# A change to a kernel

A Trainium2 kernel in raw Bass. Each change is traced through the code before it is run; then its result is given, and at the end why.

## The kernel

This version passes the check below. Parts that the changes do not touch are left out, as marked.

~~~python
from contextlib import ExitStack
import numpy as np
import concourse.bass as bass
from concourse import mybir
F32 = mybir.dt.float32
BF16 = mybir.dt.bfloat16
U32 = mybir.dt.uint32
I32 = mybir.dt.int32
U8 = mybir.dt.uint8
ALU = mybir.AluOpType
ACT = mybir.ActivationFunctionType
AX = mybir.AxisListType
P = 128
BATCH, SEQ, D = 32, 64, 256
TOK = BATCH * SEQ
NT = TOK // P
# ... lines 17 to 19 left out
NE, TOPK = 8, 2
F0 = 1024
M1 = 512
GT = TOPK * NT + NE - 1
PH, PKEYS, PDK = 8, 64, 128
PE_N = PKEYS * PKEYS
# ... lines 26 to 30 left out
NC, G2, SUB = PE_N // P, 2 * P, 16
# ... lines 32 to 42 left out
        self.sem, self.n = sem, 0
    def up(self):
        self.n += 1
        return self.sem, 1
class Space:
    pass
def bcast(a, names, shape, /, **sizes):
    return a.rearrange(names, **sizes).to_broadcast(shape)
def memory(nc, root):
    m = Space()
    def sb(name, shape, dt=F32):
# ... lines 54 to 61 stand in the diff
    m.iota8 = sb("iota8", [P, NT, NE])
    m.iotag = sb("iotag", [P, GT, NE])
    m.b1c = sb("b1c", [P, NE, F0 // P])
    m.m1c = sb("m1c", [P, NE, M1 // P])
    m.m2c = sb("m2c", [P, NE, M1 // P])
    m.ybias = sb("ybias", [P, NE, D])
    m.cond1 = sb("cond1", [COND + 2, BATCH])
    m.gg1 = sb("gg1", [COND + 2, NE])
    m.rw = sb("rw", [P, KD, NE])
    m.wgw = sb("wgw", [P, KD, NE])
# ... lines 72 to 74 left out
    m.gate = sb("gate", [P, NT, TOPK])
    m.slots = sb("slots", [P, TOPK, NT], U32)
# ... lines 77 to 84 left out
    m.tokens4 = sb("tokens4", [P, 4 * D])
    m.weights = sb("weights", [P, NE * REG])
    m.hmask = sb("hmask", [P, 8, 1])
    mask4 = sb("mask4", [P, SEQ // 4], U32)
    m.mask4, m.mask8 = mask4, mask4[:, :].bitcast(U8)
    m.mneg = sb("mneg", [P, 1, SEQ])
    m.valid = sb("valid", [P, 3])
    m.mx = sb("mx", [P, 2, HEADS])
    m.nmx = sb("nmx", [P, 2, HEADS])
    m.rsum = sb("rsum", [P, 2, HEADS])
    m.rinv = sb("rinv", [P, 2, HEADS])
    m.ssq = sb("ssq", [P, NT])
    m.rms = sb("rms", [P, NT])
# ... lines 98 to 104 stand in the diff
    m.idx8 = sb("idx8", [P, NT, 8], U32)
    m.ntile = sb("ntile", [P, NE])
    m.upto_e = sb("upto_e", [P, NE])
    m.base_e = sb("base_e", [P, NE])
    m.thr = sb("thr", [P, NE, 16])
    m.sums = sb("sums", [P, NT, NE])
    m.slot_r = sb("slot_r", [P, TOPK, NT])
    m.slot_t = sb("slot_t", [P, TOPK, NT])
    m.slot_f = sb("slot_f", [P, TOPK, NT])
    m.te = sb("te", [P, GT, NE])
# ... lines 115 to 121 stand in the diff
        def carve(*shape):
            nonlocal at
            n = int(np.prod(shape))
            piece, at = m.weights[:, at:at + n], at + n
            if len(shape) == 1:
                return piece
            names = " ".join(f"d{j}" for j in range(len(shape)))
            return piece.rearrange(f"p ({names}) -> p {names}", **{f"d{j}": shape[j] for j in range(len(shape))})
        return carve
    carve = carver((NE - NA) * REG)
# ... lines 132 to 138 left out
    m.prb = [carve(HEADS, SEQ), by_head(m.tokens4[:, :])]
# ... lines 140 to 145 left out
    m.gmod = m.tokens4[:, 0:2 * D].rearrange("p (n d) -> p n d", n=2)
    m.xnt = m.tokens4[:, 2 * D:].rearrange("p (n c t) -> p n c t", n=2, c=KD)
# ... lines 148 to 151 left out
    m.rows_hot = [m.hs[k][:, :].bitcast(BF16).rearrange("p (i j) -> p i j", j=P) for k in range(TOPK)]
    m.tiles_hot = [m.ht[k][:, 0:3 * NT * GT // 2].bitcast(BF16).rearrange("p (m i j) -> p m i j", m=3, j=GT) for k in range(TOPK)]
# ... lines 154 to 157 left out
    m.hid = carve(NC, G2)
    m.hidf = m.hid.rearrange("p c t -> p (c t)")
# ... lines 160 to 163 left out
    m.up = carve(NC, D)
    m.wkey = carve(KD, 2 * PH * PKEYS)
    m.xnT = carve(KD, TOK)
    m.placed = carve(P * SUB // 2).bitcast(BF16).rearrange("p (t a) -> p t a", t=SUB)
    m.iota_hi = m.iotag[:, :, :].rearrange("p j e -> p (j e)")[:, 0:NC * SUB // 2].bitcast(BF16).rearrange("p (a t) -> p a t", t=SUB)
    m.iota_lo = m.iotap[:, 0:P // 2].bitcast(BF16)
    attf = m.att[:, :, :].rearrange("p n d -> p (n d)")
    m.lo, m.hi, m.hw = [], [], []
    for n in range(2):
        o = n * 2048
# ... lines 174 to 180 stand in the diff
    m.w16 = s0[:, 512:640]
    m.j16 = s0[:, 640:768].bitcast(U32)
    m.packs = s1[:, 0:384]
    m.di = s1[:, 384:512].bitcast(BF16).rearrange("p (s m h) -> p s m h", s=2, m=16)
    m.key_f = s1[:, 512:768]
    m.i1h = s1[:, 768:832].bitcast(BF16)
    m.i2h = s1[:, 832:896].bitcast(BF16)
    m.q_h = s1[:, 896:960].bitcast(BF16)
    m.cand = m.ybias_f[:, 0:432].rearrange("p (h j) -> p h j", h=PH)
    m.cand2 = m.ybias_f[:, 432:864].rearrange("p (h j) -> p h j", h=PH)
# ... lines 191 to 195 left out
    m.prod2 = m.rest.bitcast(BF16).rearrange("p (m n) -> p m n", m=16)
# ... lines 197 to 199 left out
    m.wpart = [m.xg[1 + n][:, 0:P * 3 // 2].bitcast(BF16).rearrange("p (a n) -> p a n", a=3) for n in range(2)]
# ... lines 201 to 205 left out
consts hmask_ready vbd_zero iotax_ready
ld_wq ld_wkvo ld_xt0 ld_xt1 ld_mask ld_x ld_small ld_w0 ld_w1 ld_rows ld_bias ld_keys ld_down ld_up
qk_proj qk_copied kbd_made v_proj v_copied scored masked nmx_ready exps_done rsum_read probs_ready
turned_p pts_copied weighed ots_copied out_proj att_kept squared
ssq_scaled sqrt_done ones_set cond_wide mod_done att_modulated att_turned xnt_copied logits_done
score_ready summed counted placed rows_ready inverse_summed slots_ready tiles_ready inverse_ready gate_diff gate_exp gate_ready
ld_first0 ld_first1 ld_first2 ld_second0 ld_second1 ld_second2 ld_second3
ld_xg0 ld_xg1 ld_xg2 st_ys0 st_ys1
x_turned xgt_copied h_done bcol_ready h_gelu y_done ys_ready
ld_mix0 ld_mix1 ld_mix2 ld_mix3 ld_mix4 ld_mix5 ld_mix6 ld_mix7 mixed
# ... lines 216 to 222 stand in the diff
    return {n: root.enter_context(nc.semaphore(n)) for n in SEMAPHORES}
def constants_pool(e, m, s, own):
    e.memset(m.ident[:, :], 0.0).then_inc(*own.up())
    e.wait_ge(own.sem, own.n)
    e.affine_select(out=m.ident[:, :], in_=m.ident[:, :], compare_op=ALU.not_equal,
                    fill=1.0, base=0, pattern=[[-1, P]], channel_multiplier=1)
    e.memset(m.ones[:, :], 1.0).then_inc(*own.up())
    e.wait_ge(own.sem, own.n)
    e.affine_select(out=m.lower[:, :], in_=m.ones[:, :], compare_op=ALU.is_gt,
                    fill=0.0, base=0, pattern=[[1, P]], channel_multiplier=-1)
# ... lines 233 to 255 left out
def loads_sp(e, m, s, io):
# ... lines 257 to 265 left out
    e.dma_start(m.x_sb[:, :, :], io["x"].rearrange("(n p) d -> p n d", p=P)).then_inc(s["ld_x"], 16)
    small = 0
    for dst, src in ((m.rw[:, :, :], rows(io["routerT"])), (m.wgw[:, :, :], rows(io["wg_W"])),
# ... lines 269 to 272 left out
                     (m.ybias[:, :, :], bcast(io["b2"], "(a e) d -> a e d", [P, NE, D], a=1)),
# ... lines 274 to 287 left out
def attention_pe(e, m, s):
    banks, ident = m.banks, m.ident
# ... lines 290 to 297 left out
    def queries_keys(g, part):
        w, c = (m.wq, m.wk)[part // KD], part % KD
        b = projection_bank("qk_copied", 4 * g + part + 1)
        if part == 0:
# ... lines 302 to 304 left out
        if g == 0 and part == KD:
# ... lines 306 to 355 left out
    for part in range(4):
        queries_keys(0, part)
# ... lines 358 to 360 left out
    for part in range(3):
        queries_keys(1, part)
# ... lines 363 to 376 left out
def attention_dve(e, m, s, own):
    banks = m.banks
    e.wait_ge(s["ld_mask"], 32)
    e.tensor_scalar(m.mneg[:, 0, :], m.mask8, -BIG, None, ALU.mult)
    e.tensor_scalar(m.scm[0][:, 0, :], m.mask8, -1.0, 1.0, ALU.mult, ALU.add).then_inc(*own.up())
# ... lines 382 to 386 left out
    e.tensor_tensor(m.valid[:, 2:3], m.valid[:, 0:1], m.valid[:, 1:2], ALU.mult).then_inc(*own.up())
    e.wait_ge(own.sem, own.n)
    e.wait_ge(s["hmask_ready"], 1)
    def keys(i):
# ... lines 391 to 394 left out
        for bb in range(2):
            t0 = tl + bb * SEQ
            for c in range(KD):
                q = e.tensor_tensor(m.kbd[bb][:, c, :, :], m.kt[g % 2][:, c:c + 1, t0:t0 + SEQ].to_broadcast([P, 8, SEQ]),
                                    m.hmask[:, :, :].to_broadcast([P, 8, SEQ]), ALU.mult)
        q.then_inc(s["kbd_made"], 1)
    def values(i):
        for bb in range(2):
# ... lines 403 to 409 left out
            for par in range(2):
                half = slice(par * SEQ, (par + 1) * SEQ)
                q = e.tensor_copy(m.vbd[i % 3][bb][half, :, par * DH:(par + 1) * DH],
                                  banks[half, vb, 0:P].rearrange("p (h d) -> p h d", h=8))
# ... lines 414 to 427 left out
    def exponents(i):
# ... lines 429 to 432 left out
        e.tensor_tensor(m.scm[n], banks[:, B_S:B_S + 2, :].rearrange("p a (h t) -> p (a h) t", h=8),
                        m.mneg[:, :, :].to_broadcast([P, HEADS, SEQ]), ALU.add).then_inc(s["masked"], 1)
# ... lines 435 to 437 left out
        e.tensor_scalar(m.nmx[:, n, :], m.mx[:, n, :], -(DH ** -0.5), None, ALU.mult).then_inc(s["nmx_ready"], 1)
# ... lines 439 to 443 left out
    def normalise(i):
# ... lines 445 to 448 left out
        e.tensor_scalar(m.rinv[:, n, :], m.rinv[:, n, :], m.valid[:, 2:3], None, ALU.mult).then_inc(*own.up())
        e.wait_ge(own.sem, own.n)
        e.tensor_tensor(m.prb[n], m.prb[n], bcast(m.rinv[:, n, :], "p (h o) -> p h o", [P, HEADS, SEQ], o=1),
                        ALU.mult).then_inc(s["probs_ready"], 1)
# ... lines 453 to 473 left out
def attention_act(e, m, s, own):
    banks = m.banks
    turn = 0
    def take_projection(g, part):
        dst, c = (m.qt, m.kt)[part // KD], part % KD
        e.wait_ge(s["qk_proj"], 4 * g + part + 1)
        if g >= 2 and part == 0:
            e.wait_ge(s["scored"], 4 * (g - 2) + 4)
        e.copy(dst[g % 2][:, c, :], banks[:, PROJ[turn % 2], :]).then_inc(s["qk_copied"], 1)
# ... lines 483 to 492 left out
    def take_turned(i):
# ... lines 494 to 496 left out
        e.copy(m.pts[:, 0:4, :].rearrange("p h t -> p (h t)"), banks[:, B_T, :])
        e.copy(m.pts[:, 4:8, :].rearrange("p h t -> p (h t)"), banks[:, B_T + 1, :]).then_inc(s["pts_copied"], 1)
# ... lines 499 to 503 left out
    for part in range(4):
        turn += 1
        take_projection(0, part)
    turn += 4
    exponentials(0)
    for part in range(3):
        turn += 1
        take_projection(1, part)
# ... lines 512 to 523 left out
def scale_sums_dve(e, s, dst, src, eps, own):
    e.tensor_scalar(dst, src, 1.0 / D, eps, ALU.mult, ALU.add).then_inc(s["ssq_scaled"], 1)
# ... lines 526 to 533 left out
    banks = m.banks
# ... lines 535 to 564 left out
def modulation_dve(e, m, s, own):
    banks = m.banks
# ... lines 567 to 573 left out
    for i in range(NT):
        n = i % 2
        e.wait_ge(s["mod_done"], i + 1)
        e.scalar_tensor_tensor(m.gmod[:, n, :], banks[:, n, D:2 * D], 1.0, m.rsbc[:, :], ALU.add, ALU.mult).then_inc(*own.up())
        e.wait_ge(own.sem, own.n)
        e.scalar_tensor_tensor(m.att[:, i, :], m.att[:, i, :], m.rms[:, i:i + 1], m.gmod[:, n, :],
                               ALU.mult, ALU.mult).then_inc(*own.up())
        e.wait_ge(own.sem, own.n)
        e.tensor_tensor(m.att[:, i, :], m.att[:, i, :], banks[:, n, 0:D], ALU.add).then_inc(s["att_modulated"], 1)
    e.wait_ge(s["logits_done"], NT)
    e.tensor_copy(m.logit[:, :, :].rearrange("p a b -> p (a b)"), banks[:, 4, 0:NT * NE]).then_inc(s["score_ready"], 1)
def modulation_act(e, m, s, own):
    def widen(i):
# ... lines 587 to 589 left out
        e.copy(m.condx[0:COND + 1, n, :].rearrange("p (b s) -> p b s", b=2),
               bcast(m.silu1[:, 2 * i:2 * i + 2], "p (b s) -> p b s", [COND + 1, 2, SEQ], s=1)).then_inc(s["cond_wide"], 1)
# ... lines 592 to 598 left out
    for i in range(NT):
# ... lines 600 to 605 left out
        e.copy(m.xnt[:, n, :, :].rearrange("p c t -> p (c t)"), m.banks[:, 2 + n, 0:2 * P]).then_inc(s["xnt_copied"], 1)
# ... lines 607 to 610 left out
def route_dve(e, m, s, r, own):
    banks, score = m.banks, m.logit
# ... lines 613 to 622 left out
    for k in range(TOPK):
        q = e.tensor_tensor(m.onehot[:, k, :, :], m.iota8[:, :, :], m.idx8[:, :, k:k + 1].to_broadcast([P, NT, NE]), ALU.is_equal)
    q.then_inc(*own.up())
    e.wait_ge(own.sem, own.n)
    e.tensor_tensor(m.both[:, :, :], m.onehot[:, 0, :, :], m.onehot[:, 1, :, :], ALU.add).then_inc(*own.up())
    e.wait_ge(own.sem, own.n)
    src = m.both[:, :, :]
    for w, dst in zip((1, 2, 4, 8), (m.before[:, :, :], m.sums[:, :, :]) * 2):
        e.tensor_copy(dst[:, 0:w, :], src[:, 0:w, :])
        e.tensor_tensor(dst[:, w:, :], src[:, w:, :], src[:, 0:NT - w, :], ALU.add).then_inc(*own.up())
# ... lines 633 to 636 left out
    e.tensor_tensor(m.thr[:, :, :], bcast(banks[:, 5, 0:NE], "p (a o) -> p a o", [P, NE, 16], o=1), m.iota16[:, :, :],
                    ALU.is_gt).then_inc(*own.up())
    e.wait_ge(own.sem, own.n)
    e.tensor_reduce(m.ntile[:, :], m.thr[:, :, :], AX.X, ALU.add).then_inc(*own.up())
    e.wait_ge(own.sem, own.n)
    src = m.ntile[:, :]
    for w, dst in zip((1, 2, 4), (m.upto_e[:, :], m.base_e[:, :], m.upto_e[:, :])):
        e.tensor_copy(dst[:, 0:w], src[:, 0:w])
        e.tensor_tensor(dst[:, w:], src[:, w:], src[:, 0:NE - w], ALU.add).then_inc(*own.up())
# ... lines 646 to 649 left out
    e.tensor_tensor(m.te[:, :, :], m.iotag[:, :, :], bcast(m.upto_e[:, :], "p (o a) -> p o a", [P, GT, NE], o=1),
# ... lines 651 to 654 left out
    e.scalar_tensor_tensor(m.sums[:, :, :], bcast(m.base_e[:, :], "p (o a) -> p o a", [P, NT, NE], o=1), float(P),
                           banks[:, 4, 0:NT * NE].rearrange("p (n k) -> p n k", k=NE), ALU.mult, ALU.add).then_inc(*own.up())
    placed = own.n
    e.wait_ge(own.sem, tiles_past)
    e.tensor_reduce(m.te_f[:, :], m.te[:, :, :], AX.X, ALU.add).then_inc(*own.up())
    tiles_counted = own.n
    e.wait_ge(own.sem, placed)
    for k in range(TOPK):
        q = e.tensor_tensor(m.onehot[:, k, :, :], m.onehot[:, k, :, :], m.sums[:, :, :], ALU.mult)
# ... lines 664 to 668 left out
    e.tensor_reduce(m.slot_f[:, :, :], m.onehot[:, :, :, :], AX.X, ALU.add).then_inc(*own.up())
    e.wait_ge(own.sem, own.n)
    e.tensor_copy(m.slots[:, :, :], m.slot_f[:, :, :]).then_inc(s["slots_ready"], 1)
    e.tensor_scalar(m.slot_t[:, :, :], m.slot_f[:, :, :], 1.0 / P, 0.5 / P - 0.5, ALU.mult, ALU.add).then_inc(*own.up())
    e.wait_ge(own.sem, own.n)
    e.tensor_scalar(m.slot_t[:, :, :], m.slot_t[:, :, :], ROUND, None, ALU.add).then_inc(*own.up())
    e.wait_ge(own.sem, own.n)
    e.tensor_scalar(m.slot_t[:, :, :], m.slot_t[:, :, :], -ROUND, None, ALU.add).then_inc(*own.up())
    e.wait_ge(own.sem, own.n)
    e.scalar_tensor_tensor(m.slot_r[:, :, :], m.slot_t[:, :, :], -float(P), m.slot_f[:, :, :], ALU.mult, ALU.add).then_inc(*own.up())
    e.wait_ge(own.sem, own.n)
    by_tile = lambda a: bcast(a, "p (i o) -> p i o", [P, NT, GT], o=1)
    for k in range(TOPK):
        rows, tiles = m.rows_hot[k], m.tiles_hot[k]
        e.tensor_tensor(tiles[:, 0, :, :], bcast(m.iotag[:, :, 0], "p (o j) -> p o j", [P, NT, GT], o=1),
                        by_tile(m.slot_t[:, k, :]), ALU.is_equal).then_inc(*own.up())
        e.tensor_tensor(rows, bcast(m.iotap[:, :], "p (o j) -> p o j", [P, NT, P], o=1),
                        bcast(m.slot_r[:, k, :], "p (i o) -> p i o", [P, NT, P], o=1), ALU.is_equal)
        e.wait_ge(own.sem, own.n)
        e.tensor_scalar(tiles[:, 1, :, :], tiles[:, 0, :, :], m.token_p[:, 0:1], None, ALU.mult)
        e.tensor_tensor(tiles[:, 2, :, :], tiles[:, 0, :, :], by_tile(m.token_t[:, :]), ALU.mult).then_inc(s["rows_ready"], 1)
    e.wait_ge(s["inverse_summed"], r + 1)
    e.tensor_copy(m.inverse[:, :], banks[:, 6, 0:GT]).then_inc(s["inverse_ready"], 1)
def route_pe(e, m, s, r):
    banks = m.banks
    e.wait_ge(s["summed"], r + 1)
    e.matmul(banks[:, 5, 0:NE], m.ones[:, :], m.sums[:, NT - 1, :], start=True, stop=True).then_inc(s["counted"], 1)
    e.matmul(banks[:, 4, 0:NT * NE], m.lower[:, :], m.both[:, :, :].rearrange("p a b -> p (a b)"), start=True, stop=False)
    e.matmul(banks[:, 4, 0:NT * NE], m.ones[:, :], m.before[:, :, :].rearrange("p a b -> p (a b)"), start=False, stop=True
             ).then_inc(s["placed"], 1)
    for k in range(TOPK):
        e.wait_ge(s["rows_ready"], TOPK * r + k + 1)
        for i in range(NT):
            for part in (1, 2):
                q = e.matmul(banks[:, 6, 0:GT], m.rows_hot[k][:, i, :], m.tiles_hot[k][:, part, i, :],
                             start=(k == 0 and i == 0 and part == 1), stop=(k == 1 and i == NT - 1 and part == 2))
# ... lines 705 to 721 left out
def experts0_pe(e, m, s):
    banks = m.banks
# ... lines 724 to 730 left out
    def outputs(j):
        x = expert_of(e, m, j)
        by = B_Y + j % 2
        e.wait_ge(s["h_gelu"], j + 1)
        if j > 1:
            e.wait_ge(s["ys_ready"], j - 1)
        for c in range(F0 // P):
            q = e.matmul(banks[:, by, 0:D], m.ht[j % 2][:, c * P:(c + 1) * P], m.weights[:, bass.ds(x * REG + 2048 + c * D, D)],
                         start=(c == 0), stop=(c == F0 // P - 1))
        q.then_inc(s["y_done"], 1)
# ... lines 741 to 743 left out
    for j in range(GT):
# ... lines 745 to 749 left out
        for half in range(2):
            for c in range(4 * half, 4 * half + 4):
                for k in range(KD):
                    q = e.matmul(banks[:, B_H + 2 * (j % 2) + half, (c % 4) * P:(c % 4 + 1) * P], w[:, k, c * P:(c + 1) * P],
# ... lines 754 to 759 left out
        else:
            outputs(j - 1)
    outputs(GT - 1)
def experts0_dve(e, m, s, own):
    banks = m.banks
# ... lines 765 to 769 left out
    def outputs(j):
        x = expert_of(e, m, j)
        e.wait_ge(s["y_done"], j + 1)
        if j > 1:
            e.wait_ge(s[f"st_ys{j % 2}"], 16 * (j // 2))
        e.tensor_tensor(m.ys[j % 2][:, :], banks[:, B_Y + j % 2, 0:D], m.ybias_f[:, bass.ds(x * D, D)], ALU.add).then_inc(s["ys_ready"], 1)
    e.wait_ge(s["tiles_ready"], 1)
    inputs(0)
    for j in range(GT):
# ... lines 779 to 784 left out
        if j > 0:
            outputs(j - 1)
    outputs(GT - 1)
def experts0_act(e, m, s):
    banks = m.banks
    for j in range(GT):
# ... lines 791 to 794 left out
        for c in range(8):
            if c % 4 == 0:
                e.wait_ge(s["h_done"], 2 * j + c // 4 + 1)
            q = e.activation(m.ht[n][:, c * P:(c + 1) * P], banks[:, B_H + 2 * n + c // 4, (c % 4) * P:(c % 4 + 1) * P],
                             ACT.Gelu, bias=m.bcol[:, n, c:c + 1])
        q.then_inc(s["h_gelu"], 1)
def store_ys_sp(e, m, s, j, ready):
    e.wait_ge(s[ready], j + 1)
    e.dma_start(m.rows_out[j * P:(j + 1) * P, :], m.ys[j % 2][:, :]).then_inc(s[f"st_ys{j % 2}"], 16)
# ... lines 804 to 819 left out
def mix_pool(e, m, s, bufs, r):
    for n in range(2):
        e.wait_ge(s[f"st_ys{n}"], 16 * YS_STORES[n] * (r + 1))
    for i in range(NT):
        for k in range(TOPK):
            n = (i * TOPK + k) % 8
# ... lines 826 to 829 left out
def mix_landed(e, s, i, k, r):
    n = (i * TOPK + k) % 8
    e.wait_ge(s[f"ld_mix{n}"], 16 * (4 * r + i // 4 + 1))
def gates0_dve(e, m, s, own):
    e.tensor_tensor(m.slot_f[:, 0, :], m.top8[:, :, 1], m.top8[:, :, 0], ALU.subtract).then_inc(s["gate_diff"], 1)
    e.wait_ge(s["gate_exp"], 1)
    e.tensor_scalar(m.slot_f[:, 0, :], m.slot_f[:, 1, :], 1.0, None, ALU.add).then_inc(*own.up())
# ... lines 837 to 839 left out
    e.tensor_tensor(m.gate[:, :, 1], m.gate[:, :, 0], m.slot_f[:, 1, :], ALU.mult).then_inc(*own.up())
# ... lines 841 to 843 left out
def mix0_dve(e, m, s, own):
    for c in range(KD):
        q = e.tensor_scalar(m.wgr[:, c, :], m.wgw[:, c, :], m.rmsw[:, c:c + 1], None, ALU.mult)
# ... lines 847 to 849 left out
    for i in range(NT):
        mix_landed(e, s, i, 0, 0)
        e.scalar_tensor_tensor(m.x_sb[:, i, :], m.mixb[(2 * i) % 8], m.gate[:, i, 0:1], m.x_sb[:, i, :], ALU.mult, ALU.add
# ... lines 853 to 855 left out
        e.scalar_tensor_tensor(m.x_sb[:, i, :], m.mixb[(2 * i + 1) % 8], m.gate[:, i, 1:2], m.x_sb[:, i, :], ALU.mult, ALU.add
                               ).then_inc(s["mixed"], 1)
def mix0_sp(e, m, s, io):
# ... lines 859 to 861 left out
    store_rows_sp(e, m, s, m.x_sb, "mixed", 0)
    e.wait_ge(s["ys_ready"], GT)
    e.dma_start(m.ybias[:, :, :], bcast(io["m3"], "(a e) d -> a e d", [P, NE, D], a=1)).then_inc(s["ld_bias"], 16)
def gating_pe(e, m, s):
    banks = m.banks
# ... lines 867 to 875 left out
    for i in range(NT):
# ... lines 877 to 882 left out
        for c in range(KD):
            q = e.transpose(banks[:, 2 + n, c * P:(c + 1) * P], m.x_sb[:, i, c * P:(c + 1) * P], m.ident[:, :])
# ... lines 885 to 888 left out
def gating_act(e, m, s):
    for n in range(2):
        e.wait_ge(s[f"st_ys{n}"], 16 * YS_STORES[n])
    for i in range(NT):
# ... lines 893 to 896 left out
        e.activation(m.ys[n][:, :], m.x_sb[:, i, :], ACT.Square, accum_out=m.ssq[:, i:i + 1]).then_inc(s["squared"], 1)
        if i > 1:
            e.wait_ge(s["gate_soft"], i - 1)
        e.copy(m.condx[:, n, :].rearrange("p (b s) -> p b s", b=2),
               bcast(m.cond1[:, 2 * i:2 * i + 2], "p (b s) -> p b s", [COND + 2, 2, SEQ], s=1)).then_inc(s["cond_gate"], 1)
# ... lines 902 to 904 left out
        e.copy(m.xnt[:, n, :, :].rearrange("p c t -> p (c t)"), m.banks[:, 2 + n, 0:2 * P]).then_inc(s["xnt_copied"], 1)
# ... lines 906 to 908 left out
def gating_dve(e, m, s, own):
    banks, score = m.banks, m.logit
    rows8 = lambda a: bcast(a, "p (n o) -> p n o", [P, NT, NE], o=1)
# ... lines 912 to 916 left out
    e.tensor_tensor(score[:, :, :], by8(4), rows8(m.rms[:, :]), ALU.mult).then_inc(*own.up())
    e.wait_ge(own.sem, own.n)
    e.wait_ge(s["gate_soft"], NT)
    e.tensor_tensor(score[:, :, :], score[:, :, :], by8(5), ALU.add).then_inc(*own.up())
# ... lines 921 to 925 left out
    e.tensor_reduce(m.smx[:, :], score[:, :, :], AX.X, ALU.add).then_inc(*own.up())
# ... lines 927 to 929 left out
    e.tensor_tensor(score[:, :, :], score[:, :, :], rows8(m.smx[:, :]), ALU.mult).then_inc(s["score_ready"], 1)
# ... lines 931 to 938 left out
def experts1_pe(e, m, s):
    banks = m.banks
# ... lines 941 to 959 left out
    for j in range(GT + 2):
# ... lines 961 to 969 left out
        if j >= 2:
# ... lines 971 to 976 left out
            for c in range(M1 // P):
                q = e.matmul(banks[:, A_Y + m2, 0:D], m.ht[m2][:, M1 + c * P:M1 + (c + 1) * P],
                             m.weights[:, bass.ds(x * REG + 3072 + c * D, D)], start=(c == 0), stop=(c == M1 // P - 1))
            q.then_inc(s["y1_done"], 1)
        if 1 <= j <= GT:
# ... lines 982 to 984 left out
            hidden(j - 1, A_H2 + m1, lambda k: m.ht[m1][:, k * P:(k + 1) * P], M1 // P, 1024, "h2_done")
def experts1_dve(e, m, s, own):
    banks = m.banks
# ... lines 988 to 994 left out
    for j in range(GT + 2):
# ... lines 996 to 1005 left out
        if j >= 2:
# ... lines 1007 to 1012 left out
            e.tensor_tensor(m.ys[m2][:, :], banks[:, A_Y + m2, 0:D], m.ybias_f[:, bass.ds(x * D, D)], ALU.add
                            ).then_inc(s["ys1_ready"], 1)
        if 1 <= j <= GT:
# ... lines 1016 to 1019 left out
            for c in range(4):
                q = e.tensor_scalar(m.ht[m1][:, M1 + c * P:M1 + (c + 1) * P], banks[:, A_H2 + m1, c * P:(c + 1) * P],
                                    m.bcol[:, m1, 4 + c:5 + c], 0.0, ALU.add, ALU.max)
            q.then_inc(s["h2_relu"], 1)
def experts1_act(e, m, s):
    banks = m.banks
    for j in range(GT):
# ... lines 1027 to 1031 left out
        for c in range(4):
            q = e.activation(m.ht[n][:, c * P:(c + 1) * P], banks[:, A_H1 + n, c * P:(c + 1) * P], ACT.Relu, bias=m.bcol[:, n, c:c + 1])
# ... lines 1034 to 1040 left out
def experts1_sp(e, m, s, io):
    e.wait_ge(s["tiles_ready"], 2)
    for j in range(FIRST1):
        load_first1(e, m, s, io, j)
    for j in range(GT):
        if FIRST1 <= j + FIRST1 - 1 < GT and j > 0:
            e.wait_ge(s["h2_done"], j)
            load_first1(e, m, s, io, j + FIRST1 - 1)
        if j == 2 * NT - 1:
            e.wait_ge(s["y1_done"], 2 * NT)
# ... lines 1051 to 1060 stand in the diff
WEIGHTS_AT = (3, 5, 7, 8, 9, 10, 11, 12)
def norms_pe(e, m, s):
    banks = m.banks
    e.wait_ge(s["ld_keys"], 32)
    e.wait_ge(s["xbt_copied"], GT)
    e.wait_ge(s["h1_relu"], GT)
    e.wait_ge(s["h2_relu"], GT)
    for c in range(KD):
        for half in range(2):
            for g in range(8):
                q = e.matmul(banks[:, 2 * c + half, g * PKEYS:(g + 1) * PKEYS], m.wqp[:, half * 8 + g, c * P:(c + 1) * P],
                             m.keyp[:, half * 8 + g, :], start=True, stop=True)
            q.then_inc(s["wkey_done"], 1)
# ... lines 1074 to 1081 stand in the diff
        for c in range(KD):
            q = e.transpose(banks[:, 4 + i % 2, c * P:(c + 1) * P], m.att[:, i, c * P:(c + 1) * P], m.ident[:, :])
        q.then_inc(s["n_turned"], 1)
def norms_act(e, m, s):
    for c in range(KD):
        for half in range(2):
            e.wait_ge(s["wkey_done"], 2 * c + half + 1)
            e.copy(m.wkey[:, c, half * 512:(half + 1) * 512], m.banks[:, 2 * c + half, :]).then_inc(s["wkey_copied"], 1)
    for n in range(2):
        e.wait_ge(s[f"st_ys{n}"], 2 * 16 * YS_STORES[n])
# ... lines 1092 to 1094 left out
            e.wait_ge(s["n_turned"], i + 1)
            for c in range(KD):
                x = e.activation(m.xnT[:, c, i * P:(i + 1) * P], m.banks[:, 4 + i % 2, c * P:(c + 1) * P],
                                 ACT.Copy, scale=m.normw[:, c:c + 1])
            x.then_inc(s["xn_ready"], 1)
    for i in range(NT):
        e.wait_ge(s["mixed"], NT + i + 1)
        if i > 1:
            e.wait_ge(s["squared"], 2 * NT + i - 1)
        e.activation(m.ys[i % 2][:, :], m.att[:, i, :], ACT.Square, accum_out=m.ssq[:, i:i + 1]).then_inc(s["squared"], 1)
# ... lines 1105 to 1112 stand in the diff
    def edges():
        e.wait_ge(s["y1_done"], GT)
        for k in range(16):
            e.memset(m.ta[:, k, :], float(FIRST[k]))
            e.memset(m.tm[:, k, :], float(k))
            e.memset(m.td[:, k, :], float(FIRST[k] - FIRST[k - 1]) if k else 0.0).then_inc(*own.up())
        e.wait_ge(own.sem, own.n)
    def group(q):
        e.wait_ge(s["squared"], 2 * NT + 4 * q + 4)
        scale_sums_dve(e, s, m.rms[:, 4 * q:4 * q + 4], m.ssq[:, 4 * q:4 * q + 4], 1e-5, own)
        invert_dve(e, s, m.rms[:, 4 * q:4 * q + 4], 3 + q, own)
        for i in range(4 * q, 4 * q + 4):
            e.tensor_scalar(m.att[:, i, :], m.att[:, i, :], m.rms[:, i:i + 1], None, ALU.mult).then_inc(s["scaled_n"], 1)
    edges()
    for i in range(NT):
        mix_landed(e, s, i, 0, 1)
        e.tensor_scalar(m.att[:, i, :], m.mixb2[(2 * i) % 8], m.gate[:, i, 0:1], None, ALU.mult).then_inc(*own.up())
        e.wait_ge(own.sem, own.n)
        mix_landed(e, s, i, 1, 1)
        e.scalar_tensor_tensor(m.att[:, i, :], m.mixb2[(2 * i + 1) % 8], m.gate[:, i, 1:2], m.att[:, i, :], ALU.mult, ALU.add
# ... lines 1133 to 1145 left out
        else:
            e.dma_start(m.up[:, o // P:(o + PART) // P, :], io["up"][o:o + PART, :].rearrange("(c p) n -> p c n", p=P)
                        ).then_inc(s["ld_up"], 16)
def iotax_pool(e, m, s):
    e.wait_ge(s["y1_done"], GT)
    e.iota(m.iota_hi, [[1, NC], [0, SUB]], base=0, channel_multiplier=0, allow_small_or_imprecise_dtypes=True)
    e.iota(m.iota_lo, [[1, P]], base=0, channel_multiplier=0, allow_small_or_imprecise_dtypes=True).then_inc(s["iotax_ready"], 1)
def similar_pe(e, m, s, i, half):
    k = 2 * i + half
    if k == 0:
# ... lines 1156 to 1161 stand in the diff
                     start=(c == 0), stop=(c == KD - 1))
# ... lines 1163 to 1171 stand in the diff
        first, marked, second = [], [], []
        for g in range(n):
            e.max(vals(g)[:, 0:8], src[:, g, :]).then_inc(*own.up())
            first.append(own.n)
            yield
        for g in range(n):
            e.wait_ge(own.sem, first[g])
            e.max_index(idxs(g)[:, 0:8], vals(g)[:, 0:8], src[:, g, :])
            yield
        for g in range(n):
# ... lines 1182 to 1186 left out
            e.max(vals(g)[:, 8:16], spare[:, g, :]).then_inc(*own.up())
            second.append(own.n)
            yield
        for g in range(n):
            e.wait_ge(own.sem, second[g])
            q = e.max_index(idxs(g)[:, 8:16], vals(g)[:, 8:16], spare[:, g, :])
            if g < n - 1:
                yield
        q.then_inc(*own.up())
        yield
# ... lines 1197 to 1203 stand in the diff
        sh = [P, PH, na, nb]
        q = e.tensor_tensor(m.cand[:, :, FIRST[a0]:FIRST[a0 + na]].rearrange("p h (a b) -> p h a b", a=na),
                            bcast(tp[:, :, 0, a0:a0 + na], "p h (a o) -> p h a o", sh, o=1),
                            bcast(tp[:, :, 1, 0:nb], "p h (o b) -> p h o b", sh, o=1), ALU.add)
    q.then_inc(*own.up())
    paired = own.n
    e.tensor_copy(m.key_f, m.topi).then_inc(s["sims_taken"], 1)
    e.wait_ge(s["sims_taken"], i + 1)
    kf = m.key_f.rearrange("p (h s m) -> p s m h", h=PH, s=2)
    for half in range(2):
        e.tensor_copy(m.di[:, half, 0, :], kf[:, half, 0, :])
        q = e.tensor_tensor(m.di[:, half, 1:16, :], kf[:, half, 1:16, :], kf[:, half, 0:15, :], ALU.subtract)
# ... lines 1216 to 1222 left out
    if i > 0:
        e.wait_ge(s["packs_turned"], i)
    e.tensor_scalar(m.packs[:, 0:P].rearrange("p (r h) -> p r h", h=PH), turned(m.w16), 0.0, None, ALU.max)
    by_rank = lambda a: a.rearrange("p m (r h) -> p m r h", h=PH)
    every_rank = lambda a: bcast(a, "p m (o h) -> p m o h", [P, 16, 16, PH], o=1)
    def compare(position, edge):
        e.tensor_tensor(by_rank(m.cmp), bcast(position, "p (o r h) -> p o r h", [P, 16, 16, PH], o=1, h=PH),
                        every_rank(edge), ALU.is_ge).then_inc(*own.up())
    def products(dst, steps):
        e.tensor_tensor(by_rank(dst), by_rank(m.cmp), every_rank(steps), ALU.mult).then_inc(*own.up())
        return own.n
    def halve(src, dst, w, ready):
        e.wait_ge(own.sem, ready)
        if w > 1:
            e.tensor_tensor(dst[:, 0:w, :], src[:, 0:2 * w:2, :], src[:, 1:2 * w:2, :], ALU.add).then_inc(*own.up())
        else:
            e.tensor_tensor(dst, src[:, 0, :], src[:, 1, :], ALU.add).then_inc(*own.up())
# ... lines 1240 to 1259 left out
    e.tensor_scalar(m.q_h, m.i1h, float(PKEYS // 2), None, ALU.is_ge).then_inc(*own.up())
# ... lines 1261 to 1266 left out
    e.scalar_tensor_tensor(m.packs[:, P:2 * P], m.q_h, -float(PKEYS // 2), m.i1h, ALU.mult, ALU.add)
# ... lines 1268 to 1275 left out
    e.scalar_tensor_tensor(m.packs[:, 2 * P:3 * P], m.q_h, float(PKEYS), m.i2h, ALU.mult, ALU.add).then_inc(s["packs_ready"], 1)
def rest_parts_dve(e, m, s, own, i):
    wpart = m.wpart[i % 2]
    e.wait_ge(s["turn_copied"], i + 1)
    e.tensor_tensor(m.wres[:, 0, :], m.banks[:, B_TR, 0:P], wpart[:, 0, :], ALU.subtract).then_inc(s["rest_taken"], 1)
    yield
    e.wait_ge(s["rest_taken"], i + 1)
    e.tensor_copy(wpart[:, 1, :], m.wres[:, 0, :]).then_inc(*own.up())
# ... lines 1284 to 1286 left out
    e.tensor_tensor(m.wres[:, 1, :], m.wres[:, 0, :], wpart[:, 1, :], ALU.subtract).then_inc(*own.up())
    made = own.n
    yield
    e.wait_ge(own.sem, made)
    e.tensor_copy(wpart[:, 2, :], m.wres[:, 1, :]).then_inc(s["kept"], 1)
def advance(work, n):
    for _ in range(n):
        next(work, None)
def keyed_pe(e, m, s):
    banks = m.banks
    def outputs(i, q):
        if q == 0:
            e.wait_ge(s["weighed_hid"], NS * (i + 1))
            if i == 0:
                e.wait_ge(s["ld_up"], 16 * SPLIT)
# ... lines 1302 to 1308 stand in the diff
        k = NQ * i + q
        b = B_HID + k % 2
        if k == 0:
            e.wait_ge(s["ld_down"], 16 * SPLIT)
            e.wait_ge(s["wkey_copied"], 4)
            e.wait_ge(s["xn_ready"], NT)
        if k > 1:
            e.wait_ge(s["gelu_done"], k - 1)
        for h in range(CQ):
            for c in range(KD):
                x = e.matmul(banks[:, b, h * P:(h + 1) * P], m.downT[:, c, (CQ * q + h) * P:(CQ * q + h + 1) * P],
                             m.xnT[:, c, i * P:(i + 1) * P], start=(c == 0), stop=(c == KD - 1))
# ... lines 1321 to 1326 stand in the diff
            x = e.transpose(banks[:, B_TR, k * P:(k + 1) * P], m.packs[:, k * P:(k + 1) * P], m.ident[:, :])
# ... lines 1328 to 1351 stand in the diff
                if k == TURN_AT:
# ... lines 1353 to 1358 stand in the diff
    banks = m.banks
    def gelu(i, q):
        k, slot = NQ * i + q, slice(i % 2 * P, (i % 2 + 1) * P)
        e.wait_ge(s["hid_done"], k + 1)
        if i > 1:
            e.wait_ge(s[f"out{i % 2}_done"], NQ * (i // 2 - 1) + q + 1)
        elif k == 0:
            e.wait_ge(s["mixed"], 2 * NT)
        e.activation(m.hid[:, CQ * q:CQ * (q + 1), slot], banks[:, B_HID + k % 2, :].rearrange("p (c t) -> p c t", c=CQ),
                     ACT.Gelu).then_inc(s["gelu_done"], 1)
    def place(i, k):
        step = NS * i + k
        e.wait_ge(s["turn_copied"], i + 1)
        if step > 0:
            e.wait_ge(s["lo_made"], step)
        e.copy(m.placed, bcast(m.turn[i % 2][:, 1, k * SUB:(k + 1) * SUB], "p (t o) -> p t o", [P, SUB, P], o=1)
               ).then_inc(s["lo_places"], 1)
    def turn_over(i):
        e.wait_ge(s["packs_turned"], i + 1)
        if i > 1:
# ... lines 1379 to 1386 stand in the diff
    for i in range(NT):
        for k in range(NS):
            if k + 2 < NS:
# ... lines 1390 to 1401 stand in the diff
        n, step = k % 2, NS * i + k
        cols = slice(k * SUB, (k + 1) * SUB)
        e.wait_ge(s["kept"], i + 1)
        if step == 0:
            e.wait_ge(s["iotax_ready"], 1)
            e.wait_ge(s["n_turned"], NT)
# ... lines 1408 to 1430 stand in the diff
    rest = rest_parts_dve(e, m, s, own, 0)
    for _ in rest:
        advance(selections[1], 6)
    for k in range(2):
        spread(0, k)
    for i in range(NT):
# ... lines 1437 to 1444 stand in the diff
            elif i + 1 < NT:
                advance(rest, 9)
                spread(i + 1, k + 2 - NS)
            if k < len(NEXT_QUOTA) and i + 1 < NT:
# ... lines 1449 to 1454 stand in the diff
    for i in range(NT):
        e.wait_ge(s["out_added"], i + 1)
        e.dma_start(out[i * P:(i + 1) * P, :], m.x_sb[:, i, :]).then_inc(s["ld_store"], 16)
    e.wait_ge(s["ld_store"], 16 * NT)
def build(nc, io, out):
    with ExitStack() as root:
        m, s = memory(nc, root), semaphores(nc, root)
        dve, act, pool = Own(s["dve_own"]), Own(s["act_own"]), Own(s["pool_own"])
        smalls = loads_sp(nc.sync, m, s, io)
        def pool_program(e):
            constants_pool(e, m, s, pool)
            experts0_pool(e, m, s)
            mix_pool(e, m, s, m.mixb, 0)
# ... lines 1468 to 1473 stand in the diff
            e.wait_ge(s["logits_done"], NT)
            for x in range(NE - NA, NE):
                load_last0(e, m, s, io, x)
            experts0_sp(e, m, s, io)
            mix0_sp(e, m, s, io)
            experts1_sp(e, m, s, io)
            norms_sp(e, m, s, io)
            keyed_sp(e, m, s, out)
        def pe_program(e):
# ... lines 1483 to 1518 left out
def layout(i):
    A = {k: np.asarray(v) for k, v in i.items()}
    x = A["x"].reshape(TOK, D)
    def cols(b):
        return b.reshape(NE, -1, P).transpose(2, 0, 1)
    order = np.arange(PE_N).reshape(2, PKEYS // 2, PKEYS).transpose(1, 0, 2).reshape(-1)
    wv = A["L0_cond_Wv"].T.reshape(D, HEADS // 2, 2, DH)
    d = dict(
# ... lines 1527 to 1530 left out
        routerT=A["L0_ffn_router_w"].T, w1T=A["L0_ffn_w1"].transpose(0, 2, 1), b1=cols(A["L0_ffn_b1"]),
# ... lines 1532 to 1534 left out
        W1=A["L1_cond_W1"], m1=cols(A["L1_cond_b1"]), W2=A["L1_cond_W2"], m2=cols(A["L1_cond_b2"]),
        W3=A["L1_cond_W3"], m3=A["L1_cond_b3"], norm_w=A["L1_ffn_norm_w"].reshape(KD, P).T,
        wqp=A["L1_ffn_wq"].reshape(D, 2 * PH, PDK).transpose(2, 1, 0),
        keysT=A["L1_ffn_keys"].transpose(3, 0, 2, 1).reshape(PDK, 2 * PH, PKEYS),
# ... lines 1539 to 1552 left out
~~~

## The check

Each version is built for the chip and then run in the instruction-level simulator with its race detector on. The run must end, and the outputs must be finite and agree with the reference within bounds. A version can fail by a data race, a semaphore race, a deadlock, NaN or inf, wrong values, a read of memory that it has not written, or a refusal by the build. The simulator fills memory that was never written with NaN and refuses most reads of bytes that still belong to an earlier tile. The race detector takes semaphore waits and drains, with what follows from them, as order. Queue order serves between TensorE's matmuls and transposes, except in the row-tile case below; on another engine it does not order a compute instruction's write after an earlier compute instruction's read, whatever the distance. It also counts as data races, when nothing orders them, two engines on one PSUM bank and 32-partition quadrant, reads included; two matmuls from different row tiles of one tiling mode into one bank and quadrant; and two Pool instructions in which different Q7 cores both read or both write the same 16 partitions, the cores being counted from each operand's start partition. A wait on an engine's compute instruction covers its earlier compute instructions. Most reads of SBUF or PSUM bytes last written under another tensor's name are refused, padding included.

## Change 1, to the kernel above

~~~diff
--- before.py
+++ after.py
@@ -54,8 +54,8 @@
         return root.enter_context(nc.sbuf_tensor(name, shape, dt))
     m.banks = root.enter_context(nc.psum_tensor("banks", [P, 8, 512], F32))
     m.ident = sb("ident", [P, P])
-    m.lower = sb("lower", [P, P])
-    m.ones = sb("ones", [P, P])
+    routing = sb("routing", [P, 2 * P + TOPK * NT * NE])
+    m.lower, m.ones = routing[:, 0:P], routing[:, P:2 * P]
     m.x_sb = sb("x_sb", [P, NT, D])
     m.att = sb("att", [P, NT, D])
     m.iota16 = sb("iota16", [P, NE, 16])
@@ -98,7 +98,7 @@
     m.silu1 = sb("silu1", [COND + 1, BATCH])
     m.condx = sb("condx", [COND + 2, 2, P])
     m.logit = sb("logit", [P, NT, NE])
-    m.onehot = sb("onehot", [P, TOPK, NT, NE])
+    m.onehot = routing[:, 2 * P:].rearrange("p (k n e) -> p k n e", k=TOPK, n=NT)
     m.both = sb("both", [P, NT, NE])
     m.before = sb("before", [P, NT, NE])
     m.top8 = sb("top8", [P, NT, 8])
@@ -115,7 +115,8 @@
     m.te_f = sb("te_f", [P, GT])
     m.ht = [sb(f"ht{n}", [P, 1024]) for n in range(2)]
     m.xg = [sb(f"xg{n}", [P, D]) for n in range(3)]
-    m.ys = [sb(f"ys{n}", [P, D]) for n in range(2)]
+    ys = sb("ys", [P, 2 * D])
+    m.ys = [ys[:, n * D:(n + 1) * D] for n in range(2)]
     m.bcol = sb("bcol", [P, 2, 8])
     m.smx = sb("smx", [P, NT])
     def carver(at):
@@ -174,7 +175,8 @@
         m.lo.append(attf[:, o:o + 1024].bitcast(BF16).rearrange("p (t a) -> p t a", t=SUB))
         m.hi.append(attf[:, o + 1024:o + 1280].bitcast(BF16).rearrange("p (a t) -> p a t", t=SUB))
         m.hw.append(attf[:, o + 1280:o + 2048].bitcast(BF16).rearrange("p (m a t) -> p m a t", m=3, t=SUB))
-    m.sims, m.rest = [m.ht[0][:, :], m.tokens4[:, :]], m.ht[1][:, :]
+    m.sims, m.rest = m.ht[0][:, :], m.ht[1][:, :]
+    m.g_parts = [[m.tokens4[:, 0:512], m.tokens4[:, 512:1024]], [ys[:, :], routing[:, :]]]
     s0, s1 = m.hs[0][:, :], m.hs[1][:, :]
     m.top = s0[:, 0:256]
     m.topi = s0[:, 256:512].bitcast(U32)
@@ -216,7 +218,7 @@
 wgr_ready cond_gate x1_turned smx_ready gate_soft
 xb_turned xbt_copied h1_done h1_relu h2_done h2_relu y1_done ys1_ready bcol1_ready
 wkey_done wkey_copied scaled_n n_turned xn_ready
-sims_done sims_copied sims_taken packs_ready packs_turned w_copied turn_copied rest_taken kept lo_places lo_made hot_ready g_done weighed_hid
+sims_done sims_copied sims_taken packs_ready packs_turned w_copied turn_copied rest_taken kept lo_places lo_made hi_ready hot_ready parts_hot g_copied g_summed g_done weighed_hid
 hid_done gelu_done out0_done out1_done out_added ld_store
 """.split()
 def semaphores(nc, root):
@@ -1051,10 +1053,10 @@
             e.dma_start(m.wqp, io["wqp"]).then_inc(s["ld_keys"], 16)
             e.dma_start(m.keyp, io["keysT"]).then_inc(s["ld_keys"], 16)
         store_ys_sp(e, m, s, j, "ys1_ready")
-B_SIM, B_HID, B_G, B_OUT, B_TR = 0, 1, 3, 5, 7
+B_SIM, B_HID, B_G, B_OUT, B_TR = 0, 1, 3, 7, 0
 NQ, NS = 8, P // SUB
 CQ = NC // NQ
-SIMILAR_AT = (2, 3)
+SIMILAR_AT = (3, 4)
 TURN_AT = 5
 NEXT_QUOTA = (24, 24, 6, 6, 200)
 LATER_QUOTA = (0, 0, 0, 0, 0, 24, 24, 24)
@@ -1074,8 +1076,8 @@
     e.wait_ge(s["ys1_ready"], GT)
     for i in range(NT):
         if i == 4:
-            for half in range(4):
-                similar_pe(e, m, s, half // 2, half % 2)
+            for half in range(2):
+                similar_pe(e, m, s, 0, half)
         e.wait_ge(s["scaled_n"], i + 1)
         if i > 1:
             e.wait_ge(s["xn_ready"], i - 1)
@@ -1105,8 +1107,8 @@
         if i % 4 == 0 and i:
             group(i // 4 - 1)
             if i == 4:
-                for half in range(4):
-                    similar_act(e, m, s, half // 2, half % 2)
+                for half in range(2):
+                    similar_act(e, m, s, 0, half)
     group(NT // 4 - 1)
 def norms_dve(e, m, s, own, selection):
     e.tensor_copy(m.gate[:, :, :], m.top8[:, :, 0:TOPK])
@@ -1156,6 +1158,8 @@
         e.wait_ge(s["wkey_copied"], 4)
     else:
         e.wait_ge(s["sims_copied"], k)
+    if i > 1:
+        e.wait_ge(s["rest_taken"], i - 1)
     e.wait_ge(s["xn_ready"], i + 1)
     for c in range(KD):
         q = e.matmul(m.banks[:, B_SIM, :], m.xnT[:, c, i * P:(i + 1) * P], m.wkey[:, c, half * 512:(half + 1) * 512],
@@ -1163,9 +1167,9 @@
     q.then_inc(s["sims_done"], 1)
 def similar_act(e, m, s, i, half):
     e.wait_ge(s["sims_done"], 2 * i + half + 1)
-    if i > 1:
-        e.wait_ge(s["sims_taken"], i - 1)
-    e.copy(m.sims[i % 2][:, half * 512:(half + 1) * 512], m.banks[:, B_SIM, :]).then_inc(s["sims_copied"], 1)
+    if i > 0:
+        e.wait_ge(s["sims_taken"], i)
+    e.copy(m.sims[:, half * 512:(half + 1) * 512], m.banks[:, B_SIM, :]).then_inc(s["sims_copied"], 1)
 def select_dve(e, m, s, own, i):
     def top16(vals, idxs, src, spare):
         n = src.shape[1]
@@ -1197,7 +1201,7 @@
         return own.n
     e.wait_ge(s["sims_copied"], 2 * i + 2)
     picked = yield from top16(lambda g: m.top[:, g * 16:(g + 1) * 16], lambda g: m.topi[:, g * 16:(g + 1) * 16],
-                              m.sims[i % 2].rearrange("p (g k) -> p g k", k=PKEYS), m.rest.rearrange("p (g k) -> p g k", k=PKEYS))
+                              m.sims.rearrange("p (g k) -> p g k", k=PKEYS), m.rest.rearrange("p (g k) -> p g k", k=PKEYS))
     e.wait_ge(own.sem, picked)
     tp = m.top.rearrange("p (h s r) -> p h s r", h=PH, s=2)
     for a0, na, nb in BLOCKS:
@@ -1302,7 +1306,7 @@
             if i > 1:
                 e.wait_ge(s["out_added"], i - 1)
         for c in range(CQ * q, CQ * (q + 1)):
-            x = e.matmul(banks[:, B_OUT + i % 2, 0:D], m.hid[:, c, i % 2 * P:(i % 2 + 1) * P], m.up[:, c, :],
+            x = e.matmul(banks[:, B_OUT, i % 2 * D:(i % 2 + 1) * D], m.hid[:, c, i % 2 * P:(i % 2 + 1) * P], m.up[:, c, :],
                          start=(c == 0), stop=(c == NC - 1))
         x.then_inc(s[f"out{i % 2}_done"], 1)
     def hidden(i, q):
@@ -1321,6 +1325,7 @@
         x.then_inc(s["hid_done"], 1)
     def turn_over(i):
         e.wait_ge(s["packs_ready"], i + 1)
+        e.wait_ge(s["sims_copied"], 2 * min(i + 2, NT))
         if i > 0:
             e.wait_ge(s["rest_taken"], i)
         for k in range(3):
@@ -1328,24 +1333,29 @@
         x.then_inc(s["packs_turned"], 1)
     def spread(i, k, tokens):
         n, step = k % 2, NS * i + k
+        g = banks[:, B_G + 2 * n:B_G + 2 * n + 2, :].rearrange("p b f -> p (b f)")
         if tokens[0] == 0:
             e.wait_ge(s["hot_ready"], step + 1)
+            e.wait_ge(s["parts_hot"], step + 1)
             if step > 1:
-                e.wait_ge(s["weighed_hid"], step - 1)
+                e.wait_ge(s["g_copied"], step - 1)
         for t in tokens:
-            for part in range(3):
-                x = e.matmul(banks[:, B_G + n, t * NC:(t + 1) * NC], m.lo[n][:, t, :], m.hw[n][:, part, :, t],
-                             start=(part == 0), stop=(part == 2))
+            e.matmul(g[:, 2 * t * NC:2 * (t + 1) * NC], m.lo[n][:, t, :], m.hw[n][:, 0:2, :, t], start=True, stop=False)
+            x = e.matmul(g[:, (2 * t + 1) * NC:2 * (t + 1) * NC], m.lo[n][:, t, :], m.hw[n][:, 2, :, t], start=False, stop=True)
         if t == SUB - 1:
             x.then_inc(s["g_done"], 1)
     for q in range(NQ):
         hidden(0, q)
+    for half in range(2):
+        similar_pe(e, m, s, 1, half)
     turn_over(0)
     for i in range(NT):
         for k in range(NS):
             spread(i, k, range(0, SUB // 2))
-            if i > 0:
-                outputs(i - 1, k)
+            if k > 0 and i > 0:
+                outputs(i - 1, k - 1)
+            elif k == 0 and i > 1:
+                outputs(i - 2, NQ - 1)
             spread(i, k, range(SUB // 2, SUB))
             if i + 1 < NT:
                 hidden(i + 1, k)
@@ -1353,6 +1363,7 @@
                     turn_over(i + 1)
             if i + 2 < NT and k in SIMILAR_AT:
                 similar_pe(e, m, s, i + 2, SIMILAR_AT.index(k))
+    outputs(NT - 2, NQ - 1)
     for q in range(NQ):
         outputs(NT - 1, q)
 def keyed_act(e, m, s):
@@ -1379,8 +1390,19 @@
             e.wait_ge(s["weighed_hid"], NS * (i - 1))
         e.copy(m.wpart[i % 2][:, 0, :], banks[:, B_TR, 0:P])
         e.copy(m.turn[i % 2].rearrange("p a n -> p (a n)"), banks[:, B_TR, P:3 * P]).then_inc(s["turn_copied"], 1)
-    for q in range(NQ):
+    def take_parts(i, k):
+        n, step = k % 2, NS * i + k
+        g = banks[:, B_G + 2 * n:B_G + 2 * n + 2, :].rearrange("p b f -> p (b f)").rearrange("p (t m c) -> p m t c", m=2, c=NC)
+        e.wait_ge(s["g_done"], step + 1)
+        if step > 1:
+            e.wait_ge(s["weighed_hid"], step - 1)
+        for part in range(2):
+            x = e.copy(m.g_parts[n][part].rearrange("p (c t) -> p t c", t=SUB), g[:, part, :, :])
+        x.then_inc(s["g_copied"], 1)
+    for q in range(NQ - 1):
         gelu(0, q)
+    for half in range(2):
+        similar_act(e, m, s, 1, half)
     turn_over(0)
     place(0, 0)
     place(0, 1)
@@ -1390,12 +1412,35 @@
                 place(i, k + 2)
             elif i + 1 < NT:
                 place(i + 1, k + 2 - NS)
-            if i + 1 < NT:
-                gelu(i + 1, k)
-                if k == TURN_AT:
-                    turn_over(i + 1)
+            if k == 0:
+                gelu(i, NQ - 1)
+            elif i + 1 < NT:
+                gelu(i + 1, k - 1)
+            take_parts(i, k)
+            if i + 1 < NT and k == TURN_AT:
+                turn_over(i + 1)
             if i + 2 < NT and k in SIMILAR_AT:
                 similar_act(e, m, s, i + 2, SIMILAR_AT.index(k))
+def keyed_pool(e, m, s):
+    def other_parts(i, k):
+        n, cols = k % 2, slice(k * SUB, (k + 1) * SUB)
+        e.wait_ge(s["hi_ready"], NS * i + k + 1)
+        e.tensor_tensor(m.hw[n][:, 1:3, :, :], bcast(m.hi[n], "p (o a) t -> p o a t", [P, 2, NC, SUB], o=1),
+                        bcast(m.wpart[i % 2][:, 1:3, cols], "p m (o t) -> p m o t", [P, 2, NC, SUB], o=1), ALU.mult
+                        ).then_inc(s["parts_hot"], 1)
+    def sum_parts(i, k):
+        one, other = m.g_parts[k % 2]
+        e.wait_ge(s["g_copied"], NS * i + k + 1)
+        e.tensor_tensor(one, one, other, ALU.add).then_inc(s["g_summed"], 1)
+    other_parts(0, 0)
+    other_parts(0, 1)
+    for i in range(NT):
+        for k in range(NS):
+            if k + 2 < NS:
+                other_parts(i, k + 2)
+            elif i + 1 < NT:
+                other_parts(i + 1, k + 2 - NS)
+            sum_parts(i, k)
 def keyed_dve(e, m, s, own, selections):
     banks = m.banks
     def spread(i, k):
@@ -1408,23 +1453,22 @@
         elif step > 1:
             e.wait_ge(s["g_done"], step - 1)
         e.tensor_tensor(m.hi[n], m.iota_hi, bcast(m.turn[i % 2][:, 0, cols], "p (o t) -> p o t", [P, NC, SUB], o=1),
-                        ALU.is_equal).then_inc(*own.up())
+                        ALU.is_equal).then_inc(s["hi_ready"], 1)
         e.wait_ge(s["lo_places"], step + 1)
         e.tensor_tensor(m.lo[n], m.placed, bcast(m.iota_lo, "p (o a) -> p o a", [P, SUB, P], o=1), ALU.is_equal
                         ).then_inc(s["lo_made"], 1)
-        e.wait_ge(own.sem, own.n)
-        e.tensor_tensor(m.hw[n], bcast(m.hi[n], "p (o a) t -> p o a t", [P, 3, NC, SUB], o=1),
-                        bcast(m.wpart[i % 2][:, :, cols], "p m (o t) -> p m o t", [P, 3, NC, SUB], o=1), ALU.mult
-                        ).then_inc(s["hot_ready"], 1)
+        e.wait_ge(s["hi_ready"], step + 1)
+        e.tensor_tensor(m.hw[n][:, 0, :, :], m.hi[n], bcast(m.wpart[i % 2][:, 0, cols], "p (o t) -> p o t", [P, NC, SUB], o=1),
+                        ALU.mult).then_inc(s["hot_ready"], 1)
     def weigh(i, k):
         t0 = (i % 2) * P + k * SUB
-        e.wait_ge(s["g_done"], NS * i + k + 1)
+        e.wait_ge(s["g_summed"], NS * i + k + 1)
         e.wait_ge(s["gelu_done"], NQ * (i + 1))
         e.tensor_tensor(m.hid[:, :, t0:t0 + SUB], m.hid[:, :, t0:t0 + SUB],
-                        banks[:, B_G + k % 2, :].rearrange("p (t c) -> p c t", c=NC), ALU.mult).then_inc(s["weighed_hid"], 1)
+                        m.g_parts[k % 2][0].rearrange("p (c t) -> p c t", t=SUB), ALU.mult).then_inc(s["weighed_hid"], 1)
     def add_out(i):
         e.wait_ge(s[f"out{i % 2}_done"], NQ * (i // 2 + 1))
-        e.tensor_tensor(m.x_sb[:, i, :], m.x_sb[:, i, :], banks[:, B_OUT + i % 2, 0:D], ALU.add).then_inc(s["out_added"], 1)
+        e.tensor_tensor(m.x_sb[:, i, :], m.x_sb[:, i, :], banks[:, B_OUT, i % 2 * D:(i % 2 + 1) * D], ALU.add).then_inc(s["out_added"], 1)
     for kind in selections[0]:
         if kind == "chain":
             advance(selections[1], 6)
@@ -1437,8 +1481,11 @@
         if i + 1 < NT:
             rest = rest_parts_dve(e, m, s, own, i + 1)
         for k in range(NS):
-            weigh(i, k)
-            if k == 0 and i > 1:
+            if k > 0:
+                weigh(i, k - 1)
+            elif i > 0:
+                weigh(i - 1, NS - 1)
+            if k == 1 and i > 1:
                 add_out(i - 2)
             if k + 2 < NS:
                 spread(i, k + 2)
@@ -1449,6 +1496,7 @@
                 advance(selections[i + 1], NEXT_QUOTA[k])
             if i + 2 < NT:
                 advance(selections[i + 2], LATER_QUOTA[k])
+    weigh(NT - 1, NS - 1)
     add_out(NT - 2)
     add_out(NT - 1)
 def keyed_sp(e, m, s, out):
@@ -1468,6 +1516,7 @@
             experts1_pool(e, m, s)
             mix_pool(e, m, s, m.mixb2, 1)
             iotax_pool(e, m, s)
+            keyed_pool(e, m, s)
         def sp_program(e):
             attention_sp(e, m, s, io)
             store_rows_sp(e, m, s, m.att, "att_modulated", 0)
~~~

### Trace

1. Hunks in order.
- `routing` [P, 768 if NT=16 gives 256+256=512] replaces `lower`, `ones` and `onehot`: P is 128, NT=2048/128=16, so 2·128 + 2·16·8 = 512 columns.
- `ys` becomes one [P,512] tensor with two halves.
- `m.sims` becomes single; `m.g_parts` has `tokens4` halves for step parity 0, and `ys`, `routing` for parity 1.
- Semaphores added: `hi_ready`, `parts_hot`, `g_copied`, `g_summed`.
- Banks: `B_OUT` 7 (was 5 and 6), `B_TR` 0 (was 7), `B_G` pairs 3,4 and 5,6. `SIMILAR_AT` is (3, 4).
- norms PE and ACT compute similarities of tile 0 only. `similar_pe` gains a `rest_taken` wait; `similar_act` waits `sims_taken` i.
- `outputs` writes half `i % 2` of bank 7. `turn_over` gains a `sims_copied` wait. `spread` on PE uses 1024 columns, two matmuls per token, and `g_copied`. `outputs` is delayed by one k.
- ACT gains `take_parts`; `gelu` is delayed by one. Pool gains `keyed_pool`. DVE makes only part 0 of `hw`, weighs one step later and reads SBUF; `add_out` moves to k == 1 and reads bank 7.

The heading figure of the first bullet is corrected here: the width is 512, not 768.

2. Space and shapes. The tensors are merged with the same totals, so there is no growth. NC = 4096/128 = 32. `g_parts` pieces are all 512 = NC·SUB columns, and the rearrange `(c t)` with t=16 gives c=32. `routing[:, :]` fits exactly.

3. PE spread geometry. For t=0 the first matmul writes columns 0:64 and the second 32:64; for t=7 it is 448:512, ending bank 3; t=8 starts at 512, in bank 4. No matmul crosses a bank. `start=True` clears bits of the whole bank and sets its own 64 columns, then the `start=False` matmul adds to columns 32:64. Earlier tokens keep their data. Part 0 lies in one half and parts 1+2 in the other; Pool adds them, so the sum is that of three parts.

4. Are banks 3 to 6 guarded? ACT reads after `g_done` step+1, and PE rewrites a pair at step only after `g_copied` step-1, which is the copy of step-2, the same parity. Step 2 waits 1, step 127 waits 126. That holds.

5. `g_parts` reuse. ACT at step waits `weighed_hid` step-1, meaning step-2 was weighed. Weighing waits `g_summed`, which follows Pool's add. First writes: `ys` was last written by ACT's Square in norms; the `squared` chain reaches DVE's scaling, `n_turned` and so on before `hot_ready`. `routing` was last read by the routing matmuls, long before. `tokens4` was last used through `xnt` of earlier phases, and all its readers precede `mixed` 2·NT, for which ACT waits in gelu(0,0). No fault is visible.

6. `hi` and `hw`. Pool reads `hi` after `hi_ready`, and PE waits both `hot_ready` and `parts_hot` before reading `hw`. DVE rewrites `hi[n]` after `g_done` step-1, which follows `parts_hot` of step-2. Is `wpart` finished when Pool reads it? `other_parts` waits only `hi_ready`; DVE's spread waits `kept` i+1 before making `hi`, so parts 1 and 2 are complete. ACT overwrites part 0 after `weighed_hid` NS·(i-1), past the last use of tile i-2. Closed by those waits. Pool works on all 128 partitions from start 0, so its cores keep to their own rows.

7. Bank 0, shared by similarities and turns. Turn_over(i+1) at k=5 waits `sims_copied` 2·min(i+3, NT); similar_pe(i+2) was issued at k=3 and 4, so its copies are drained. The next similar_pe(i+3) waits `rest_taken` i+2, which is DVE's read for tile i+1, and that read itself waited for `turn_copied` i+2. ACT and DVE on bank 0: `wres` is taken after `turn_copied`, and the next ACT read of bank 0 needs a later PE write. Ordered.

8. Deadlock. ACT's first similar_act(1,0) waits `sims_taken` 1 from selection 0, whose inputs were copied in norms. PE hidden(0,7) needs `gelu_done` 6, and ACT issues seven before it turns. PE hidden(1,1) needs 8, and gelu(0,7) is at ACT i=0, k=0. gelu(2,0) at i=1, k=1 needs `out0_done` 1; PE issues outputs(0,0) at i=1, k=1 after `weighed_hid` 8, which DVE produces at i=1, k=0 from `g_summed` 8. gelu(2,7) at i=2, k=0 needs 8, given by outputs(0,7) at PE i=2, k=0. similar_act(i+2) at k=3 needs selection i+1 past its first picks; the quotas give about 72 plus 54 steps before. No cycle appears, though the yields in left-out lines limit that count.

9. Bank 7. Previously outputs of even and odd tiles had separate banks 5 and 6; now `banks[:, B_OUT, i % 2 * D:(i % 2 + 1) * D]` puts both in bank 7. Accumulation first: on PE outputs(0,7) is at i=2, k=0 and outputs(1,0) at i=2, k=1, so one group ends before the next `start=True`. The finished half keeps its data, so values stay right.

10. Does anything keep DVE's read of one half away from PE's writes to the other? DVE: `if k == 1 and i > 1: add_out(i - 2)`, so add_out(0) is issued at i=2, k=1 after weigh(2,0), and waits `out0_done` 8. PE: outputs(1,0) at i=2, k=1 waits `weighed_hid` NS·2 = 16, and `if i > 1: e.wait_ge(s["out_added"], i - 1)` does not apply for i=1. `weighed_hid` 16 comes from weigh(1,7), at DVE i=2, k=0, earlier than add_out(0). Spread(2,1) before it waits `hot_ready` 18, made at i=1, k=7, and `g_copied` 16. Neither follows add_out(0). The first DVE signal after add_out(0) that PE needs is spread(2,3)'s `hot_ready` 20, waited for at k=3, after outputs(1,0) and outputs(1,1).

11. In the other direction, add_out(0) waits only for tile 0's semaphore, and outputs(1,*) raise `out1_done`. For a middle tile, outputs(5,0) waits `out_added` 4 (tiles 0 to 3), while add_out(4) is issued after weigh(6,0); it is unordered again. At the end add_out(14) waits `out0_done` 64 while PE goes straight from outputs(14,7) to outputs(15,0), needing only `weighed_hid` 128 and `out_added` 14. The PSUM page says any two engines on one bank and quadrant collide, disjoint columns included. Here both span all four quadrants.

12. Weighing. The finding is an unordered TensorE write against a VectorE read in bank 7, from i=2 onward, on every tile. Values would agree in order of data, and no deadlock or illegal operand was found ahead of it. The forecast is a PSUM bank data race between `outputs(1, 0)` and `add_out(0)`.

Verdict before the run: it fails with a data race (chance of passing: 4 in 100).

### Result

The version failed with a data race.

~~~text
PsumBankConflict: PSUM bank conflict (core 0): DVE READ(banks) and the earlier PE WRITE(banks) both use PSUM bank 7, partitions 0-31, and nothing orders them: the earlier instruction is PE instruction #4046 and engine DVE is only synchronized with PE instructions through #3975.
Prior Instruction I-11598 :  PE Matmult out=[dt.float32@banks_set+3840:[[4096, 128], [1, 256]]] in=[dt.float32@weights_set+17920:[[32768, 128], [1, 256]], dt.float32@weights_set+1664:[[32768, 128], [1, 128]]] start_tensor_calc=False stop_tensor_calc=False tile_size=(128, 128) tile_position=(0, 0) 
Current Instruction I-22679 : DVE TensorTensor wait:S[out0_done]>=8 out=[dt.float32@x_sb_set:[[4096, 128], [1, 256]]] in=[dt.float32@x_sb_set:[[4096, 128], [1, 256]], dt.float32@banks_set+3584:[[4096, 128], [1, 256]]] op=AluOpType.add  update:S[out_added]++1
~~~

## Trying a fix

Steps 10 and 11 found this fault: the DVE read waiting for `out0_done` 8 is `add_out(0)`, and PE #4046, past #3975, writes `outputs(1, 0)` in bank 7's other half. Before its first matmul, tile i must wait until `out_added` reaches i.

~~~diff
--- before.py
+++ after.py
@@ -1304,6 +1304,6 @@
             if i == 0:
                 e.wait_ge(s["ld_up"], 16 * SPLIT)
-            if i > 1:
-                e.wait_ge(s["out_added"], i - 1)
+            if i > 0:
+                e.wait_ge(s["out_added"], i)
         for c in range(CQ * q, CQ * (q + 1)):
             x = e.matmul(banks[:, B_OUT, i % 2 * D:(i % 2 + 1) * D], m.hid[:, c, i % 2 * P:(i % 2 + 1) * P], m.up[:, c, :],
~~~

`add_out(i - 1)` follows the previous group's last matmul, and tile i's first one now follows that read, so bank 7 alternates, the tail included. The new risk is a deadlock: PE waits at tile i+1, k=1, while DVE needs only `g_summed` of k=0, `gelu_done` and `outputs(i - 1, 7)`, all issued earlier. After the loop, `outputs(14, 7)` frees `add_out(14)`. A second fault resting on left-out yields or aliases remains possible. Chance of passing: 87 in 100.

The patched version passed the check.

The pass confirms that the tile-by-tile wait closes the race and hides no second fault from the check; the patched version was not run on a chip. The patch cures the fault and keeps both halves of bank 7. It gives up the overlap of `add_out(i - 1)` with `outputs(i, 0)`. The forecast's "DVE needs only" is false: `spread` there also waits for `g_done` and `lo_places`. It also misnames the reported write. `weigh(2, 0)` orders DVE after the last matmul of `spread(2, 0)`. If that is #3975 and only matmuls are numbered, #4046 is 71 further: 8 of `hidden(3, 0)`, 16 of `spread(2, 1)`, 4 of `outputs(1, 0)`, 16 of `spread(2, 1)`, 8 of `hidden(3, 1)`, 16 of `spread(2, 2)`, and then the third of `outputs(1, 1)`. `outputs(1, 0)` is unordered with the same read, and the wait added before it covers both calls.

## Why change 1 failed

The rule that decides the case, in the check and on the Trainium skill's PSUM page, goes by bank and 32-partition quadrant, so disjoint columns do not help. Before the change `B_OUT + i % 2` gave banks 5 and 6, and the guard on `out_added` for the tile two back was enough. A chip is exposed too: the page records `PSUM_COLLISION` and mostly wrong read data when the two accesses overlap in time.

The trace in hindsight. Step 10 decided it, by comparing `weighed_hid` 16 and `hot_ready` 20 with the place of `add_out(0)`; it found `outputs(1, 1)`, where the reported write lies by the count above, unordered as well as `outputs(1, 0)`. Step 11's further tiles recount correctly. Step 5 is wrong in "`routing` was last read by the routing matmuls": after them DVE multiplies `m.onehot`, now part of `routing`, and reduces it into `m.slot_f`. Step 5's account of `tokens4` rested on left-out lines, and step 8 allowed for unseen yields. The patched version keeps those parts, so its pass settles both doubts for the simulator. Step 1's 768 was corrected there to 512.

To carry over. When double-buffered matmul outputs move from two PSUM banks into column halves of one, check that each tile's first write waits for the previous tile's read by the other engine, not just for the read of the tile two back.
